# A change to a kernel

A Trainium2 kernel in raw Bass. Each change is traced through the code before it is run; then its result is given, and at the end why.

## The inputs

The reference program's inputs, by name, type and shape:

~~~text
x: float32 [32, 128, 128]
itok_B_0_2: int32 [32]
itok_B_0_7: int32 [32]
fside_BxSxS_0: float32 [32, 128, 128]
itok_B_0_5: int32 [32]
L0_cond_W1: float32 [128, 32]
L0_cond_b1: float32 [32]
L0_cond_v: float32 [32]
L1_cond_weight: float32 [8, 128, 128]
L1_cond_bias: float32 [8, 128]
L2_cond_wi: float32 [5, 128, 512]
L2_cond_wo: float32 [5, 512, 128]
L2_cond_swi: float32 [2, 128, 512]
L2_cond_swo: float32 [2, 512, 128]
L2_cond_g1: float32 [384, 128]
L2_cond_g2: float32 [128, 3]
L3_cond_braak_embed: float32 [6, 128]
~~~

## The kernel

This version passes the check below. Parts that the changes do not touch are left out, as marked.

~~~python
from contextlib import ExitStack
import concourse.bass as bass
from concourse import mybir
F32 = mybir.dt.float32
F32R = mybir.dt.float32r
BF16 = mybir.dt.bfloat16
I32 = mybir.dt.int32
ALU = mybir.AluOpType
ACT = mybir.ActivationFunctionType
AX = mybir.AxisListType.X
GS = 4
NEG = -1e30
class Group:
    def __init__(self, number, slot, turn):
        self.n, self.p, self.turn = number, slot, turn
        self.first = isinstance(number, int) and number == 0
        self.fresh = isinstance(turn, int) and turn == 0
def fixed(n):
    return Group(n, n % 2, n // 2)
def looped(i, off):
    return Group(i * 2 + off, off % 2, i + off // 2)
def build(nc, x, tok_mask, tok_subj, side, tok_stage, w1, b1, v, subj_w, subj_b, wi, wo, swi, swo, g1, g2, embed, out):
    B, S, D = x.shape
    A = w1.shape[1]
    NSUB = subj_w.shape[0]
    NEXP, _, F = wi.shape
    NSTAGE = embed.shape[0]
    NSH = swi.shape[0]
    FC = F // 128
    NG = B // GS
    EX = 1 + NSH
    CH = EX * FC
    NH = 3
    N = GS * S
    assert S == 128 and D == 128 and GS * A == 128 and NG % 2 == 0 and N == 512
    with ExitStack() as ctx:
        def sb(name, shape, dt=F32):
            return ctx.enter_context(nc.sbuf_tensor(name, shape, dt))
        def sem(name):
            return ctx.enter_context(nc.semaphore(name))
# ... lines 41 to 43 left out
        identb = sb("identb", [128, 128], BF16)
        ones = sb("ones", [128, 128])
        masks = sb("masks", [128, NEXP, S], BF16)
        toks = sb("toks", [1, 3, B], I32)
        tokb = sb("tokb", [128, 2, B], I32)
        tokf = sb("tokf", [128, 2, B])
        row_i = sb("row_i", [128, 1], I32)
        row = sb("row", [128, 1])
        is0 = sb("is0", [128, B])
        is1 = sb("is1", [128, B])
        up = sb("up", [128, 1])
        down = sb("down", [128, 1])
        cnt = sb("cnt", [128, B])
# ... lines 57 to 68 stand in the diff
        swi_h = sb("swi_h", [128, NSH, F], F32R)
        swi_l = sb("swi_l", [128, NSH, F], F32R)
        swo_in = sb("swo_in", [128, NSH, FC, D])
        swo_h = sb("swo_h", [128, NSH, FC, D], F32R)
        swo_l = sb("swo_l", [128, NSH, FC, D], F32R)
        g1_sb = sb("g1_sb", [128, EX, D])
        g2_sb = sb("g2_sb", [128, EX])
        x_in = [sb(f"x_in{p}", [128, GS, D]) for p in range(2)]
        mask_in = [sb(f"mask_in{p}", [128, GS, S], BF16) for p in range(2)]
        wsub = [sb(f"wsub{p}", [128, GS, D]) for p in range(2)]
        wi_in = [sb(f"wi_in{p}", [128, GS, F]) for p in range(2)]
        wo_in = [sb(f"wo_in{p}", [128, GS, FC, D]) for p in range(2)]
        side_in = [sb(f"side_in{p}", [128, GS, D]) for p in range(2)]
        emb_in = [sb(f"emb_in{p}", [128, GS, S]) for p in range(2)]
        x2t = [sb(f"x2t{p}", [128, GS, S]) for p in range(2)]
# ... lines 84 to 91 stand in the diff
        rec1 = sb("rec1", [128, GS])
        p1 = sb("p1", [128, GS, S])
        pn = sb("pn", [128, GS, S])
        pnt = sb("pnt", [128, GS, S])
# ... lines 96 to 107 left out
        x3t = sb("x3t", [128, GS, S])
# ... lines 109 to 123 left out
        ld_tok = sems("ld_tok", 3)
        ld_tokb, ld_w1, ld_rows, ld_subj, ld_bias, ld_swi, ld_swo, ld_gate = (
            sem(n) for n in ("ld_tokb", "ld_w1", "ld_rows", "ld_subj", "ld_bias", "ld_swi", "ld_swo",
                             "ld_gate"))
# ... lines 128 to 141 stand in the diff
        h_ps, h_sb, hl_sb, hid_used, eo_sb = (sem(n) for n in ("h_ps", "h_sb", "hl_sb", "hid_used", "eo_sb"))
        g1_ps, gprod_sb, g2_ps, gnmax_sb, gsh_sb, gexp_sb, gsum_sb, grec_sb, gw_sb, x3_sb = (
            sem(n) for n in ("g1_ps", "gprod_sb", "g2_ps", "gnmax_sb", "gsh_sb", "gexp_sb", "gsum_sb", "grec_sb",
                             "gw_sb", "x3_sb"))
        kt_ps, kt_sb, qt_sb, x3n_ps, x3n_sb, at_ps, nmax2_sb, p2_sb, rec2_sb, p2t_ps, p2t_sb, pv_ps, out_rdy = (
            sem(n) for n in ("kt_ps", "kt_sb", "qt_sb", "x3n_ps", "x3n_sb", "at_ps", "nmax2_sb", "p2_sb", "rec2_sb",
                             "p2t_ps", "p2t_sb", "pv_ps", "out_rdy"))
        def flat(t):
            return t[:].rearrange("p b s -> p (b s)")
        def acc_of(g, e):
            return ab[(EX * g.p + e) % 2]
        ALL = slice(0, GS)
        def one(b):
            return slice(b, b + 1)
        def count(samples):
            return samples.stop - samples.start
        def picks(eng, g, row, entries):
            return [eng.value_load(toks[0:1, row, bass.ds(g.n * GS + b, 1)], min_val=0, max_val=entries - 1)
                    for b in range(GS)]
        def front_bank(g):
# ... lines 162 to 167 stand in the diff
            with eng.Fori(0, (NG - 2 - peeled) // 2) as i:
                for u in range(2):
# ... lines 170 to 176 left out
        def _(sp):
            def load_x(g):
                sp.dma_start(x_in[g.p][:], x[bass.ds(g.n * GS, GS)].rearrange("b s d -> s b d")).then_inc(ld_x[g.p], 16)
            def load_mask(g, kinds):
                for b in range(GS):
                    sp.dma_start(mask_in[g.p][:, b, :], masks[:, bass.ds(kinds[b], 1), :]).then_inc(ld_mask[g.p], 16)
            def load_front(g):
                kinds = picks(sp, g, 0, NEXP)
# ... lines 185 to 192 stand in the diff
                    sp.dma_start(wi_in[g.p][:, b, :],
                                 wi[bass.ds(kinds[b], 1)].rearrange("o d f -> d (o f)")).then_inc(ld_wi[g.p], 16)
                for b in range(GS):
                    sp.dma_start(wo_in[g.p][:, b, :, :],
                                 wo[bass.ds(kinds[b], 1)].rearrange("o (c f) d -> f (o c) d", c=FC)).then_inc(ld_wo[g.p], 16)
            def load_side(g):
                if not g.fresh or not isinstance(g.n, int):
                    sp.wait_ge(h_ps, CH * g.n + 1)
                sp.dma_start(side_in[g.p][:],
                             side[bass.ds(g.n * GS, GS)].rearrange("b s d -> s b d")).then_inc(ld_side[g.p], 16)
            def store(g, b, count):
# ... lines 204 to 221 stand in the diff
                load_side(gm)
                if gf is not None and not (isinstance(gf.n, int) and gf.n == NG - 1):
                    load_front(Group(gf.n + 1, 1 - gf.p, gf.turn + gf.p))
                if gb_ is not None:
                    sp.wait_ge(out_rdy, GS * (gb_.n + 1))
# ... lines 227 to 234 left out
        def _(pool):
# ... lines 236 to 239 left out
            pool.wait_ge(pool_set, 4)
            nc.gpsimd.affine_select(out=ident[:], in_=ident[:], compare_op=ALU.not_equal, fill=1.0, base=0,
                                    pattern=[[-1, 128]], channel_multiplier=1).then_inc(ident_set, 1)
            nc.gpsimd.affine_select(out=masks[:, 0, :], in_=masks[:, 0, :], compare_op=ALU.is_ge, fill=NEG, base=0,
                                    pattern=[[-1, S]], channel_multiplier=1).then_inc(masks_set, 1)
            nc.gpsimd.affine_select(out=masks[:, 1, :], in_=masks[:, 1, :], compare_op=ALU.is_ge, fill=NEG, base=0,
                                    pattern=[[1, S]], channel_multiplier=-1).then_inc(masks_set, 1)
# ... lines 247 to 259 stand in the diff
                stages = picks(pool, g, 2, NSTAGE)
                for b in range(GS):
                    pool.dma_start(emb_in[g.p][:, b, :],
                                   embed[bass.ds(stages[b], 1)].to_broadcast([128, S])).then_inc(ld_emb[g.p], 16)
            def split_x2(g):
                pool.wait_ge(x2h_sb, g.n + 1)
                if not g.fresh:
                    pool.wait_ge(h_ps, CH * (g.n - 1))
# ... lines 268 to 274 stand in the diff
            def step(gb_, gm, gf):
                if gf is not None and not gf.fresh:
                    load_wsub(gf)
# ... lines 278 to 310 stand in the diff
                    nc.scalar.activation(p1[:, b, :], front_bank(g)[:, b, :], ACT.Exp, bias=nmax1[:, b:b + 1],
                                         accum_out=sum1[:, b:b + 1]).then_inc(p1_sb, 1)
            def copy_pnt(g):
                act.wait_ge(pnt_ps, g.n + 1)
                nc.scalar.copy(flat(pnt), flat(front_bank(g))).then_inc(pnt_sb, 1)
            def copy_x1(g):
                act.wait_ge(x1_ps, g.n + 1)
                nc.scalar.copy(flat(x1t), flat(front_bank(g))).then_inc(x1_sb, 1)
            def split_x2(g):
                act.wait_ge(x2_sb, g.n + 1)
                if not g.fresh:
                    act.wait_ge(h_ps, CH * (g.n - 1))
                nc.scalar.activation(x2h[g.p][:], flat(x2t[g.p]), ACT.Identity).then_inc(x2h_sb, 1)
# ... lines 324 to 343 left out
            def exp2(g, samples=ALL):
                act.wait_ge(nmax2_sb, GS * g.n + samples.stop)
# ... lines 346 to 348 left out
            def copy_p2t(g, samples=ALL):
                act.wait_ge(p2t_ps, GS * g.n + samples.stop)
                nc.scalar.copy(p2t[:, samples, :], back_bank(g, samples.start)[:, samples, :]
# ... lines 352 to 373 stand in the diff
                    if c % FC == 2 and c > FC:
                        expert_out(gm, c // FC - 1)
                    if gb_ is not None:
# ... lines 377 to 381 left out
                        if c == 7:
                            exp2(gb_)
# ... lines 384 to 397 stand in the diff
                        if c == 7:
                            copy_x1(gf)
                        if c == 9:
                            split_x2(gf)
                expert_out(gm, EX - 1)
            def back(g):
                copy_kt(g)
                gate(g)
# ... lines 406 to 413 stand in the diff
                copy_p2t(g, one(3))
# ... lines 415 to 450 stand in the diff
                nc.vector.tensor_scalar(cnt[:], is0[:], up[:, 0:1], float(S - 1), ALU.mult, ALU.add).then_inc(cnt_set, 1)
                dve.wait_ge(cnt_set, 5)
                nc.vector.scalar_tensor_tensor(out=cnt[:], in0=is1[:], scalar=down[:, 0:1], in1=cnt[:],
                                               op0=ALU.mult, op1=ALU.add).then_inc(cnt_set, 1)
            def subjects():
                for n in range(2):
                    dve.wait_ge(subj_ps, n + 1)
                    half = slice(n * NSUB // 2, (n + 1) * NSUB // 2)
                    nc.vector.tensor_tensor(subj_t[:, half, :], hb[n][:],
                                            ident[:].rearrange("p (o s) -> p o s", o=1).to_broadcast([128, GS, S]),
# ... lines 461 to 466 stand in the diff
            def norm1(g):
                dve.wait_ge(p1_sb, GS * (g.n + 1))
                nc.vector.tensor_tensor(den1[:], sum1[:], cnt[:, bass.ds(g.n * GS, GS)], ALU.mult).then_inc(den1_sb, 1)
                dve.wait_ge(den1_sb, g.n + 1)
                nc.vector.reciprocal(rec1[:], den1[:]).then_inc(rec1_sb, 1)
                dve.wait_ge(rec1_sb, g.n + 1)
# ... lines 473 to 475 left out
            def add_bias(g):
                dve.wait_ge(x2_ps, g.n + 1)
                if not g.fresh:
                    dve.wait_ge(x3_sb, EX * GS * (g.n - 1))
                nc.vector.tensor_tensor(x2t[g.p][:], front_bank(g)[:],
                                        bias[:, bass.ds(g.n * GS, GS)].rearrange("p (b o) -> p b o", o=1)
                                        .to_broadcast([128, GS, S]), ALU.add).then_inc(x2_sb, 1)
# ... lines 483 to 487 left out
            def gate1(g):
                dve.wait_ge(g1_ps, g.n + 1)
                nc.vector.scalar_tensor_tensor(
                    out=gprod[:], in0=gb[:, 0, 0:GS].rearrange("p (b o) -> p b o", o=1).to_broadcast([128, GS, EX]),
                    scalar=0.0, in1=g2_sb[:].rearrange("p (o e) -> p o e", o=1).to_broadcast([128, GS, EX]),
                    op0=ALU.max, op1=ALU.mult).then_inc(gprod_sb, 1)
            def gate2(g):
                dve.wait_ge(g2_ps, g.n + 1)
                logits = gb[:, 1, 0:GS * EX].rearrange("p (b e) -> p b e", e=EX)
                nc.vector.tensor_reduce(gnmax[:], logits, AX, ALU.max, negate=True).then_inc(gnmax_sb, 1)
# ... lines 498 to 504 stand in the diff
                nc.vector.reciprocal(grec[:], gsum[:]).then_inc(grec_sb, 1)
                dve.wait_ge(grec_sb, g.n + 1)
# ... lines 507 to 513 stand in the diff
                        mix(g, b, e, EX * GS * g.n + GS * (e - 1) + b + 1)
            def mix(g, b, e, before):
                if e:
                    dve.wait_ge(x3_sb, before)
                nc.vector.scalar_tensor_tensor(out=x3t[:, b, :], in0=eo[:, e, b, :], scalar=gw[:, b, e:e + 1],
                                               in1=(x3t if e else x2t[g.p])[:, b, :], op0=ALU.mult,
                                               op1=ALU.add).then_inc(x3_sb, 1)
# ... lines 521 to 524 left out
            def norm2(g, samples=ALL):
                dve.wait_ge(p2_sb, GS * g.n + samples.stop)
                nc.vector.reciprocal(rec2[:, samples], sum2[:, samples]).then_inc(rec2_sb, count(samples))
            def result(g, samples=ALL):
                dve.wait_ge(pv_ps, GS * g.n + samples.stop)
                dve.wait_ge(x3n_sb, g.n + 1)
                dve.wait_ge(rec2_sb, GS * g.n + samples.stop)
                for b in range(samples.start, samples.stop):
                    nc.vector.scalar_tensor_tensor(out=out_sb[:, bass.ds(g.n * GS + b, 1), :],
                                                   in0=back_bank(g, b)[:, b, :], scalar=rec2[:, b:b + 1],
# ... lines 535 to 552 stand in the diff
                        hidden_low(gm, c)
                    if gb_ is not None:
                        if c == 1:
# ... lines 556 to 565 stand in the diff
                    if gb_ is not None:
                        if c == 2:
                            gate3(gb_)
                        if c == 6:
# ... lines 570 to 597 stand in the diff
            pipeline(dve, front, step, back)
        @block.tensor
        def _(pe):
            def columns():
                pe.wait_ge(rows_set, 1)
                pe.wait_ge(pool_set, 4)
# ... lines 604 to 606 left out
            def subjects():
                pe.wait_ge(ld_subj, 16)
                for n in range(NSUB):
                    t = nc.tensor.transpose(hb[n // GS][:, n % GS, :], subj_in[:, n, :], ident[:])
                    if n % GS == GS - 1:
                        t.then_inc(subj_ps, 1)
                pe.wait_ge(onehot_set, 1)
                pe.wait_ge(ld_bias, 16)
                pe.wait_ge(cols_set, 1)
                nc.tensor.matmul(gb[:, 0, 0:B], bias_rows[:], onehot[:], start=True, stop=True).then_inc(bias_ps, 1)
            def x_turn(g):
                pe.wait_ge(ld_x[g.p], 16 * (g.turn + 1))
                if not g.fresh:
                    pe.wait_ge(x2_sb, g.n)
                for b in range(GS):
# ... lines 622 to 638 stand in the diff
                    t = nc.tensor.transpose(front_bank(g)[:, b, :], pn[:, b, :], ident[:])
                t.then_inc(pnt_ps, 1)
            def pooled(g):
                pe.wait_ge(pnt_sb, g.n + 1)
                for b in range(GS):
                    m = nc.tensor.matmul(front_bank(g)[:, b, :], x_in[g.p][:, b, :], pnt[:, b, :], start=True, stop=True)
                m.then_inc(x1_ps, 1)
# ... lines 646 to 651 left out
            def hid(g, c):
                e, k = c // FC, c % FC
                cols = slice(k * 128, (k + 1) * 128)
# ... lines 655 to 707 left out
            def key_turn(g):
                pe.wait_ge(ld_side[g.p], 16 * (g.turn + 1))
                for b in range(GS):
# ... lines 711 to 717 stand in the diff
                t.then_inc(x3n_ps, count(samples))
            def scores2(g, samples=ALL):
                pe.wait_ge(qt_sb, GS * g.n + samples.stop)
                if back_bank(g, 0) is kb:
                    pe.wait_ge(x3n_sb, g.n + 1)
                for b in range(samples.start, samples.stop):
                    m = nc.tensor.matmul(back_bank(g, b)[:, b, :], qt[:, b, :], kt[:, b, :], start=True, stop=True)
                m.then_inc(at_ps, count(samples))
            def p2_turn(g, samples=ALL):
                pe.wait_ge(p2_sb, GS * g.n + samples.stop)
                for b in range(samples.start, samples.stop):
                    t = nc.tensor.transpose(back_bank(g, b)[:, b, :], p2[:, b, :], ident[:])
                t.then_inc(p2t_ps, count(samples))
            def attend(g, samples=ALL):
                pe.wait_ge(p2t_sb, GS * g.n + samples.stop)
                for b in range(samples.start, samples.stop):
                    m = nc.tensor.matmul(back_bank(g, b)[:, b, :], p2t[:, b, :], side_in[g.p][:, b, :],
                                         start=True, stop=True)
                m.then_inc(pv_ps, count(samples))
            def front(g):
                h = fixed(1)
# ... lines 739 to 759 stand in the diff
                for c in range(CH + 2):
                    if c == CH and gb_ is not None:
                        attend(gb_)
# ... lines 763 to 766 left out
                    if gb_ is not None:
# ... lines 768 to 774 left out
                        if c == 6:
                            scores2(gb_)
                        if c == 8:
# ... lines 778 to 790 stand in the diff
                        if c == 7:
                            pooled(gf)
                        if c == 8:
                            subject(gf)
            def back(g):
                pe.wait_ge(out_rdy, GS * g.n)
# ... lines 797 to 809 stand in the diff
        "L2_cond_g2", "L3_cond_braak_embed"]
def kernel(**inputs):
# ... lines 812 to 823 left out
~~~

## The check

Each version is built for the chip and then run in the instruction-level simulator with its race detector on. The run must end, and the outputs must be finite and agree with the reference within bounds. A version can fail by a data race, a semaphore race, a deadlock, NaN or inf, wrong values, a read of memory that it has not written, or a refusal by the build. The simulator fills memory that was never written with NaN and refuses most reads of bytes that still belong to an earlier tile.

## Change 1, to the kernel above

~~~diff
--- before.py
+++ after.py
@@ -57,12 +57,18 @@
         onehot = sb("onehot", [NSUB, B])
         bias_rows = sb("bias_rows", [NSUB, D])
         bias = sb("bias", [128, B])
-        w1p = sb("w1p", [128, GS, 128])
         w1_in = sb("w1_in", [128, A])
         rows_in = sb("rows_in", [1, 2, A])
         rows_rep = sb("rows_rep", [1, 2, GS, A])
         cols = sb("cols", [128, 2])
-        vp = sb("vp", [128, GS, 128])
+        w1_h = sb("w1_h", [128, GS, A], F32R)
+        w1_l = sb("w1_l", [128, GS, A], F32R)
+        is_lo = sb("is_lo", [128, 1])
+        v_h = sb("v_h", [128, 1], F32R)
+        v_neg = sb("v_neg", [128, 1])
+        vs = sb("vs", [128, 128], F32R)
+        kind0 = sb("kind0", [128, S], BF16)
+        kind1 = sb("kind1", [128, S], BF16)
         subj_in = sb("subj_in", [128, NSUB, D])
         subj_t = sb("subj_t", [128, NSUB, D])
         swi_in = sb("swi_in", [128, NSH, F])
@@ -84,8 +90,10 @@
         x2h = [sb(f"x2h{p}", [128, N], F32R) for p in range(2)]
         x2l = [sb(f"x2l{p}", [128, N], F32R) for p in range(2)]
         out_sb = sb("out_sb", [128, B, D])
-        xt = sb("xt", [128, GS, S])
-        th = sb("th", [128, S])
+        xt_h = sb("xt_h", [128, N], F32R)
+        xt_l = sb("xt_l", [128, N], F32R)
+        th = sb("th", [128, N])
+        ths = sb("ths", [128, N], F32R)
         nmax1 = sb("nmax1", [128, GS])
         sum1 = sb("sum1", [128, GS])
         den1 = sb("den1", [128, GS])
@@ -128,14 +136,14 @@
         ld_x, ld_mask, ld_wsub, ld_wi, ld_wo, ld_side, ld_emb = (
             sems(n) for n in ("ld_x", "ld_mask", "ld_wsub", "ld_wi", "ld_wo", "ld_side", "ld_emb"))
         st_out = sem("st_out")
-        pool_set, masks_set, ident_set, tok_set, cnt_set, pads_zero, w1p_set, rows_set, cols_ps, cols_set, vp_set = (
-            sem(n) for n in ("pool_set", "masks_set", "ident_set", "tok_set", "cnt_set", "pads_zero", "w1p_set",
-                             "rows_set", "cols_ps", "cols_set", "vp_set"))
-        onehot_set = sem("onehot_set")
+        pool_set, masks_set, ident_set, tok_set, cnt_set, rep_zero, w1_set, rows_set, cols_ps, cols_set, vs_set = (
+            sem(n) for n in ("pool_set", "masks_set", "ident_set", "tok_set", "cnt_set", "rep_zero", "w1_set",
+                             "rows_set", "cols_ps", "cols_set", "vs_set"))
+        onehot_set, kinds_set, mask0_set, lo_set = (sem(n) for n in ("onehot_set", "kinds_set", "mask0_set", "lo_set"))
         bias_ps, bias_set, subj_ps, subj_set, sw_hi, sw_lo = (
             sem(n) for n in ("bias_ps", "bias_set", "subj_ps", "subj_set", "sw_hi", "sw_lo"))
-        xt_ps, xt_sb, z_ps, th_sb, sc_ps, nmax1_sb, p1_sb, den1_sb, rec1_sb, pn_sb = (
-            sem(n) for n in ("xt_ps", "xt_sb", "z_ps", "th_sb", "sc_ps", "nmax1_sb", "p1_sb", "den1_sb", "rec1_sb",
+        xt_ps, xth_sb, xtl_sb, z_ps, th_sb, ths_sb, sc_ps, nmax1_sb, p1_sb, den1_sb, rec1_sb, pn_sb = (
+            sem(n) for n in ("xt_ps", "xth_sb", "xtl_sb", "z_ps", "th_sb", "ths_sb", "sc_ps", "nmax1_sb", "p1_sb", "den1_sb", "rec1_sb",
                              "pn_sb"))
         pnt_ps, pnt_sb, x1_ps, x1_sb, x2_ps, x2_sb, x2h_sb, x2l_sb = (
             sem(n) for n in ("pnt_ps", "pnt_sb", "x1_ps", "x1_sb", "x2_ps", "x2_sb", "x2h_sb", "x2l_sb"))
@@ -162,6 +170,11 @@
             return kb if isinstance(g.n, int) and g.n == 1 else fb
         def back_bank(g, b):
             return (fb, hb[0], hb[1], hb[2])[b] if isinstance(g.n, int) and g.n == NG - 1 else kb
+        def mixed(g, samples):
+            if samples == ALL:
+                return EX * GS * (g.n + 1)
+            b = samples.start
+            return EX * (GS * g.n + b - b % 2) + 2 * (EX - 1) + b % 2 + 1
         def pipeline(eng, front, step, back, peeled=0):
             front(fixed(0))
             step(None, fixed(0), fixed(1))
@@ -185,8 +198,8 @@
                 sp.wait_ge(x2_ps, g.n - 1)
                 load_x(g)
                 load_mask(g, kinds)
-            def load_mid(g, kinds=None):
-                kinds = kinds or picks(sp, g, 0, NEXP)
+            def load_mid(g):
+                kinds = picks(sp, g, 0, NEXP)
                 if not g.fresh:
                     sp.wait_ge(hid_used, CH * (g.n - 2) + FC)
                 for b in range(GS):
@@ -204,18 +217,27 @@
                 sp.dma_start(out[bass.ds(g.n * GS + b, count)].rearrange("b s d -> s b d"),
                              out_sb[:, bass.ds(g.n * GS + b, count), :]).then_inc(st_out, 16)
             def front(g):
-                for n, t in enumerate((tok_mask, tok_subj, tok_stage)):
+                def token_row(n):
+                    t = (tok_mask, tok_subj, tok_stage)[n]
                     sp.dma_start(toks[:, n, :], t.rearrange("(a b) -> a b", a=1)).then_inc(ld_tok[n], 16)
-                    if n == 0:
-                        load_x(g)
+                token_row(0)
+                load_x(g)
+                for n, t in enumerate((tok_mask, tok_subj)):
+                    sp.dma_start(tokb[:, n, :], t.rearrange("(a b) -> a b", a=1).to_broadcast([128, B])).then_inc(ld_tokb, 16)
+                sp.dma_start(w1_in[:], w1).then_inc(ld_w1, 16)
+                for n, t in enumerate((b1, v)):
+                    sp.dma_start(rows_in[:, n, :], t.rearrange("(o a) -> o a", o=1)).then_inc(ld_rows, 16)
                 sp.dma_start(subj_in[:], subj_w.rearrange("s o h -> o s h")).then_inc(ld_subj, 16)
+                token_row(1)
+                load_x(fixed(1))
+                sp.dma_start(bias_rows[:], subj_b).then_inc(ld_bias, 16)
+                token_row(2)
                 sp.wait_ge(ld_tok[0], 16)
-                kinds = picks(sp, g, 0, NEXP)
-                sp.wait_ge(masks_set, 3)
-                load_mask(g, kinds)
-                load_x(fixed(1))
-                load_mid(g, kinds)
-                load_mask(fixed(1), picks(sp, fixed(1), 0, NEXP))
+                load_mid(g)
+                sp.dma_start(swi_in[:], swi.rearrange("e d f -> d e f")).then_inc(ld_swi, 16)
+                sp.dma_start(swo_in[:], swo.rearrange("e (c f) d -> f e c d", c=FC)).then_inc(ld_swo, 16)
+                sp.dma_start(g1_sb[:], g1.rearrange("(c k) d -> k c d", c=EX)).then_inc(ld_gate, 16)
+                sp.dma_start(g2_sb[:], g2).then_inc(ld_gate, 16)
             def step(gb_, gm, gf):
                 if gf is not None:
                     load_mid(gf)
@@ -247,13 +269,10 @@
             nc.gpsimd.affine_select(out=masks[:, 2:NEXP, :], in_=masks[:, 2:NEXP, :], compare_op=ALU.not_equal,
                                     fill=NEG, base=0, pattern=[[0, NEXP - 2], [-1, S]],
                                     channel_multiplier=1).then_inc(masks_set, 1)
-            pool.dma_start(bias_rows[:], subj_b).then_inc(ld_bias, 16)
-            pool.dma_start(swi_in[:], swi.rearrange("e d f -> d e f")).then_inc(ld_swi, 16)
-            pool.dma_start(swo_in[:], swo.rearrange("e (c f) d -> f e c d", c=FC)).then_inc(ld_swo, 16)
-            pool.dma_start(g1_sb[:], g1.rearrange("(c k) d -> k c d", c=EX)).then_inc(ld_gate, 16)
-            pool.dma_start(g2_sb[:], g2).then_inc(ld_gate, 16)
             def load_wsub(g):
                 subjs = picks(pool, g, 1, NSUB)
+                if g.first:
+                    pool.wait_ge(subj_set, 2)
                 for b in range(GS):
                     pool.dma_start(wsub[g.p][:, b, :], subj_t[:, bass.ds(subjs[b], 1), :]).then_inc(ld_wsub[g.p], 16)
             def load_emb(g):
@@ -268,7 +287,7 @@
                 nc.gpsimd.tensor_tensor(x2l[g.p][:], flat(x2t[g.p]), x2h[g.p][:].bitcast(F32),
                                         ALU.subtract).then_inc(x2l_sb, 1)
             def query(g, samples=ALL):
-                pool.wait_ge(x3_sb, EX * (GS * g.n + samples.stop))
+                pool.wait_ge(x3_sb, mixed(g, samples))
                 pool.wait_ge(ld_emb[g.p], 16 * GS * (g.turn + 1))
                 nc.gpsimd.tensor_tensor(qt[:, samples, :], x3t[:, samples, :], emb_in[g.p][:, samples, :],
                                         ALU.add).then_inc(qt_sb, count(samples))
@@ -278,33 +297,27 @@
                 if gb_ is not None:
                     query(gb_)
                 load_emb(gm)
-                if gf is not None and not gf.fresh:
+                if gf is not None:
                     split_x2(gf)
             def front(g):
                 pool.wait_ge(ld_tok[1], 16)
-                pool.wait_ge(ld_tok[2], 16)
-                pool.wait_ge(subj_set, 2)
                 load_wsub(g)
                 load_wsub(fixed(1))
                 split_x2(g)
-                split_x2(fixed(1))
+                pool.wait_ge(ld_tok[2], 16)
             def back(g):
                 for b in range(GS):
                     query(g, one(b))
             pipeline(pool, front, step, back)
         @block.scalar
         def _(act):
-            act.dma_start(w1_in[:], w1).then_inc(ld_w1, 16)
-            for n, t in enumerate((b1, v)):
-                act.dma_start(rows_in[:, n, :], t.rearrange("(o a) -> o a", o=1)).then_inc(ld_rows, 16)
-            for n, t in enumerate((tok_mask, tok_subj)):
-                act.dma_start(tokb[:, n, :], t.rearrange("(a b) -> a b", a=1).to_broadcast([128, B])).then_inc(ld_tokb, 16)
-            def copy_xt(g):
+            def high_xt(g):
                 act.wait_ge(xt_ps, g.n + 1)
-                nc.scalar.copy(flat(xt), flat(front_bank(g))).then_inc(xt_sb, 1)
+                nc.scalar.activation(xt_h[:], flat(front_bank(g)), ACT.Identity).then_inc(xth_sb, 1)
             def tanh(g):
                 act.wait_ge(z_ps, g.n + 1)
-                nc.scalar.activation(th[:], front_bank(g)[:, 0, :], ACT.Tanh, bias=cols[:, 0:1]).then_inc(th_sb, 1)
+                for t in (th, ths):
+                    nc.scalar.activation(t[:], flat(front_bank(g)), ACT.Tanh, bias=cols[:, 0:1]).then_inc(th_sb, 1)
             def exp1(g):
                 act.wait_ge(nmax1_sb, g.n + 1)
                 for b in range(GS):
@@ -352,22 +365,17 @@
                                ).then_inc(p2t_sb, count(samples))
             def front(g):
                 h = fixed(1)
-                copy_xt(g)
+                high_xt(g)
                 act.wait_ge(cols_set, 1)
                 tanh(g)
-                copy_xt(h)
+                high_xt(h)
                 exp1(g)
                 tanh(h)
                 copy_pnt(g)
+                copy_x1(g)
                 exp1(h)
-                copy_x1(g)
+                split_x2(g)
                 copy_pnt(h)
-                split_x2(g)
-                act.wait_ge(ld_swi, 16)
-                nc.scalar.activation(swi_h[:], swi_in[:], ACT.Identity).then_inc(sw_hi, 1)
-                copy_x1(h)
-                act.wait_ge(ld_swo, 16)
-                nc.scalar.activation(swo_h[:], swo_in[:], ACT.Identity).then_inc(sw_hi, 1)
             def step(gb_, gm, gf):
                 for c in range(CH):
                     hidden(gm, c)
@@ -384,14 +392,21 @@
                         if c == 9:
                             copy_p2t(gb_)
                     if gf is not None and gf.fresh:
+                        if c == 0:
+                            act.wait_ge(ld_swi, 16)
+                            nc.scalar.activation(swi_h[:], swi_in[:], ACT.Identity).then_inc(sw_hi, 1)
                         if c == 1:
+                            copy_x1(gf)
+                            act.wait_ge(ld_swo, 16)
+                            nc.scalar.activation(swo_h[:], swo_in[:], ACT.Identity).then_inc(sw_hi, 1)
+                        if c == 3:
                             split_x2(gf)
                     elif gf is not None:
                         if c == 0:
-                            copy_xt(gf)
-                        if c == 1:
+                            high_xt(gf)
+                        if c == 2:
                             tanh(gf)
-                        if c == 3:
+                        if c == 4:
                             exp1(gf)
                         if c == 6:
                             copy_pnt(gf)
@@ -406,8 +421,8 @@
                 exp2(g, one(0))
                 exp2(g, one(1))
                 copy_p2t(g, one(0))
+                copy_p2t(g, one(1))
                 exp2(g, one(2))
-                copy_p2t(g, one(1))
                 exp2(g, one(3))
                 copy_x3n(g)
                 copy_p2t(g, one(2))
@@ -415,36 +430,62 @@
             pipeline(act, front, step, back)
         @block.vector
         def _(dve):
-            def setup():
-                nc.vector.memset(rows_rep[:], 0.0).then_inc(pads_zero, 1)
-                nc.vector.memset(w1p[:], 0.0).then_inc(pads_zero, 1)
-                nc.vector.memset(vp[:], 0.0).then_inc(pads_zero, 1)
+            def setup1():
+                nc.vector.memset(rows_rep[:], 0.0).then_inc(rep_zero, 1)
+                for q in range(4):
+                    nc.vector.memset(is_lo[q * 32:(q + 1) * 32, :], float(q % 2)).then_inc(lo_set, 1)
+                dve.wait_ge(ld_w1, 16)
+                w1_wide = w1_in[:].rearrange("p (o a) -> p o a", o=1).to_broadcast([128, GS, A])
+                nc.vector.tensor_copy(w1_h[:], w1_wide).then_inc(w1_set, 1)
+                dve.wait_ge(w1_set, 1)
+                nc.vector.tensor_tensor(w1_l[:], w1_wide, w1_h[:].bitcast(F32), ALU.subtract).then_inc(w1_set, 1)
                 dve.wait_ge(ld_rows, 32)
-                dve.wait_ge(pads_zero, 3)
+                dve.wait_ge(rep_zero, 1)
                 nc.vector.tensor_tensor(rows_rep[:], rows_rep[:],
                                         rows_in[:].rearrange("o n (u a) -> o n u a", u=1)
                                         .to_broadcast([1, 2, GS, A]), ALU.add).then_inc(rows_set, 1)
-                dve.wait_ge(ld_w1, 16)
-                for b in range(GS):
-                    nc.vector.tensor_copy(w1p[:, b, b * A:(b + 1) * A], w1_in[:]).then_inc(w1p_set, 1)
+            def setup2():
                 dve.wait_ge(cols_ps, 2)
+                dve.wait_ge(lo_set, 4)
                 nc.vector.tensor_copy(cols[:], gb[:, 2, 0:2]).then_inc(cols_set, 1)
                 dve.wait_ge(cols_set, 1)
-                for b in range(GS):
-                    rows = slice(b * A, (b + 1) * A)
-                    nc.vector.tensor_scalar(vp[rows, b, :], vp[rows, b, :], cols[rows, 1:2], None,
-                                            ALU.add).then_inc(vp_set, 1)
+                nc.vector.tensor_copy(v_h[:], cols[:, 1:2]).then_inc(vs_set, 1)
+                dve.wait_ge(vs_set, 1)
+                nc.vector.tensor_scalar(v_neg[0:64, :], v_h[0:64, :].bitcast(F32), -1.0, None,
+                                        ALU.mult).then_inc(vs_set, 1)
+                nc.vector.tensor_tensor(v_neg[64:128, :], v_h[64:128, :].bitcast(F32), cols[64:128, 1:2],
+                                        ALU.subtract).then_inc(vs_set, 1)
+                dve.wait_ge(vs_set, 3)
+                nc.vector.tensor_scalar(vs[:], ones[:], v_neg[:, 0:1], None, ALU.mult).then_inc(vs_set, 1)
                 dve.wait_ge(ident_set, 1)
                 nc.vector.tensor_copy(identb[:], ident[:]).then_inc(ident_set, 1)
+            def kinds():
                 dve.wait_ge(pool_set, 4)
                 nc.vector.tensor_copy(row[:], row_i[:]).then_inc(tok_set, 1)
                 dve.wait_ge(ld_tokb, 32)
                 nc.vector.tensor_copy(tokf[:], tokb[:]).then_inc(tok_set, 1)
+                dve.wait_ge(masks_set, 3)
+                nc.vector.tensor_tensor(kind0[:], masks[:, 0, :], masks[:, 2, :], ALU.subtract).then_inc(kinds_set, 1)
+                nc.vector.tensor_tensor(kind1[:], masks[:, 1, :], masks[:, 2, :], ALU.subtract).then_inc(kinds_set, 1)
                 dve.wait_ge(tok_set, 2)
+                nc.vector.tensor_scalar(is0[:], tokf[:, 0, :], 0.0, None, ALU.is_equal).then_inc(cnt_set, 1)
+                nc.vector.tensor_scalar(is1[:], tokf[:, 0, :], 1.0, None, ALU.is_equal).then_inc(cnt_set, 1)
                 nc.vector.tensor_scalar(onehot[:], tokf[0:NSUB, 1, :], row[0:NSUB, 0:1], None,
                                         ALU.is_equal).then_inc(onehot_set, 1)
-                nc.vector.tensor_scalar(is0[:], tokf[:, 0, :], 0.0, None, ALU.is_equal).then_inc(cnt_set, 1)
-                nc.vector.tensor_scalar(is1[:], tokf[:, 0, :], 1.0, None, ALU.is_equal).then_inc(cnt_set, 1)
+            def make_masks(g):
+                dve.wait_ge(cnt_set, 2)
+                dve.wait_ge(kinds_set, 2)
+                for b in range(GS):
+                    nc.vector.scalar_tensor_tensor(out=mask_in[g.p][:, b, :], in0=kind0[:],
+                                                   scalar=is0[:, g.n * GS + b:g.n * GS + b + 1], in1=masks[:, 2, :],
+                                                   op0=ALU.mult, op1=ALU.add).then_inc(mask0_set, 1)
+                for b in range(GS):
+                    dve.wait_ge(mask0_set, 2 * GS * g.n + b + 1)
+                    nc.vector.scalar_tensor_tensor(out=mask_in[g.p][:, b, :], in0=kind1[:],
+                                                   scalar=is1[:, g.n * GS + b:g.n * GS + b + 1],
+                                                   in1=mask_in[g.p][:, b, :],
+                                                   op0=ALU.mult, op1=ALU.add).then_inc(mask0_set, 1)
+            def counts():
                 nc.vector.tensor_scalar(up[:], row[:], 1.0, float(2 - S), ALU.mult, ALU.add).then_inc(cnt_set, 1)
                 nc.vector.tensor_scalar(down[:], row[:], -1.0, 1.0, ALU.mult, ALU.add).then_inc(cnt_set, 1)
                 dve.wait_ge(cnt_set, 4)
@@ -461,6 +502,14 @@
                                             ALU.add).then_inc(subj_set, 1)
                 dve.wait_ge(bias_ps, 1)
                 nc.vector.tensor_copy(bias[:], gb[:, 0, 0:B]).then_inc(bias_set, 1)
+            def low_xt(g):
+                dve.wait_ge(xth_sb, g.n + 1)
+                nc.vector.tensor_tensor(xt_l[:], flat(front_bank(g)), xt_h[:].bitcast(F32),
+                                        ALU.subtract).then_inc(xtl_sb, 1)
+            def stack_tanh(g):
+                dve.wait_ge(th_sb, 2 * (g.n + 1))
+                nc.vector.scalar_tensor_tensor(out=ths[:], in0=ths[:].bitcast(F32), scalar=is_lo[:, 0:1], in1=th[:],
+                                               op0=ALU.mult, op1=ALU.subtract).then_inc(ths_sb, 1)
             def max1(g):
                 dve.wait_ge(sc_ps, g.n + 1)
                 nc.vector.tensor_reduce(nmax1[:], front_bank(g)[:], AX, ALU.max, negate=True).then_inc(nmax1_sb, 1)
@@ -498,7 +547,7 @@
                 dve.wait_ge(gnmax_sb, g.n + 1)
                 nc.vector.tensor_tensor(gsh[:], logits, gnmax[:].rearrange("p (b o) -> p b o", o=1)
                                         .to_broadcast([128, GS, EX]), ALU.add).then_inc(gsh_sb, 1)
-            def gate3(g, mixed=True):
+            def gate3(g, mixes=True):
                 dve.wait_ge(gexp_sb, g.n + 1)
                 nc.vector.tensor_reduce(gsum[:], gexp[:], AX, ALU.add).then_inc(gsum_sb, 1)
                 dve.wait_ge(gsum_sb, g.n + 1)
@@ -507,7 +556,7 @@
                 nc.vector.tensor_tensor(gw[:], gexp[:], grec[:].rearrange("p (b o) -> p b o", o=1)
                                         .to_broadcast([128, GS, EX]), ALU.mult).then_inc(gw_sb, 1)
                 dve.wait_ge(gw_sb, g.n + 1)
-                if not mixed:
+                if not mixes:
                     return
                 for e in range(EX):
                     for b in range(GS):
@@ -535,18 +584,22 @@
                                                    in1=x3n[:, b, :], op0=ALU.mult, op1=ALU.add).then_inc(out_rdy, 1)
             def front(g):
                 h = fixed(1)
-                setup()
+                setup1()
+                kinds()
+                setup2()
+                low_xt(g)
+                make_masks(g)
+                stack_tanh(g)
+                subjects()
+                counts()
+                low_xt(h)
                 max1(g)
+                make_masks(h)
                 norm1(g)
-                subjects()
+                stack_tanh(h)
                 max1(h)
+                add_bias(g)
                 norm1(h)
-                add_bias(g)
-                dve.wait_ge(sw_hi, 1)
-                nc.vector.tensor_tensor(swi_l[:], swi_in[:], swi_h[:].bitcast(F32), ALU.subtract).then_inc(sw_lo, 1)
-                add_bias(h)
-                dve.wait_ge(sw_hi, 2)
-                nc.vector.tensor_tensor(swo_l[:], swo_in[:], swo_h[:].bitcast(F32), ALU.subtract).then_inc(sw_lo, 1)
             def step(gb_, gm, gf):
                 for c in range(CH):
                     if c >= FC:
@@ -556,10 +609,22 @@
                             gate1(gb_)
                         if c == 2:
                             gate2(gb_)
-                    if gf is not None and not gf.fresh:
+                    if gf is not None and gf.fresh:
+                        if c == 0:
+                            dve.wait_ge(sw_hi, 1)
+                            nc.vector.tensor_tensor(swi_l[:], swi_in[:], swi_h[:].bitcast(F32),
+                                                    ALU.subtract).then_inc(sw_lo, 1)
                         if c == 2:
-                            max1(gf)
-                        if c == 4:
+                            add_bias(gf)
+                            dve.wait_ge(sw_hi, 2)
+                            nc.vector.tensor_tensor(swo_l[:], swo_in[:], swo_h[:].bitcast(F32),
+                                                    ALU.subtract).then_inc(sw_lo, 1)
+                    elif gf is not None:
+                        if c == 0:
+                            low_xt(gf)
+                        if c == 2:
+                            stack_tanh(gf)
+                        if c == 5:
                             norm1(gf)
                         if c == 8:
                             add_bias(gf)
@@ -570,28 +635,31 @@
                             max2(gb_)
                         if c == 8:
                             norm2(gb_)
+                    if gf is not None and not gf.fresh and c == 3:
+                        max1(gf)
                 if gb_ is not None:
                     result(gb_)
             def back(g):
-                def shares(b):
-                    for e in range(EX):
-                        mix(g, b, e, EX * (GS * g.n + b) + e)
+                def shares(b, experts):
+                    for e in experts:
+                        for i in (b, b + 1):
+                            mix(g, i, e, EX * (GS * g.n + b) + 2 * (e - 1) + i - b + 1)
                 gate1(g)
                 gate2(g)
-                gate3(g, mixed=False)
-                shares(0)
-                shares(1)
+                gate3(g, mixes=False)
+                shares(0, range(EX))
+                shares(2, range(1))
                 max2(g, one(0))
-                shares(2)
+                shares(2, range(1, 2))
                 max2(g, one(1))
-                shares(3)
+                shares(2, range(2, EX))
                 norm2(g, one(0))
+                norm2(g, one(1))
                 max2(g, one(2))
-                norm2(g, one(1))
                 max2(g, one(3))
                 result(g, one(0))
+                result(g, one(1))
                 norm2(g, one(2))
-                result(g, one(1))
                 norm2(g, one(3))
                 result(g, one(2))
                 result(g, one(3))
@@ -622,17 +690,19 @@
                     t = nc.tensor.transpose(front_bank(g)[:, b, :], x_in[g.p][:, b, :], ident[:])
                 t.then_inc(xt_ps, 1)
             def z(g):
-                pe.wait_ge(xt_sb, g.n + 1)
-                for b in range(GS):
-                    m = nc.tensor.matmul(front_bank(g)[:, 0, :], w1p[:, b, :], xt[:, b, :], start=b == 0, stop=b == GS - 1)
-                m.then_inc(z_ps, 1)
+                pe.wait_ge(xtl_sb, g.n + 1)
+                zb, wh, wl = flat(front_bank(g)), w1_h[:].rearrange("p b a -> p (b a)"), w1_l[:].rearrange("p b a -> p (b a)")
+                nc.tensor.matmul(zb, wh, xt_h[:], start=True, stop=False)
+                nc.tensor.matmul(zb, wl, xt_h[:], start=False, stop=False)
+                nc.tensor.matmul(zb, wh, xt_l[:], start=False, stop=True).then_inc(z_ps, 1)
             def scores1(g):
-                pe.wait_ge(th_sb, g.n + 1)
-                pe.wait_ge(ld_mask[g.p], 16 * GS * (g.turn + 1))
-                for b in range(GS):
-                    nc.tensor.matmul(front_bank(g)[:, b, :], identb[:], mask_in[g.p][:, b, :], start=True, stop=False)
-                    m = nc.tensor.matmul(front_bank(g)[:, b, :], vp[:, b, :], th[:], start=False, stop=True)
-                m.then_inc(sc_ps, 1)
+                pe.wait_ge(ths_sb, g.n + 1)
+                if g.fresh:
+                    pe.wait_ge(mask0_set, 2 * GS * (g.n + 1))
+                else:
+                    pe.wait_ge(ld_mask[g.p], 16 * GS * g.turn)
+                nc.tensor.matmul(flat(front_bank(g)), identb[:], flat(mask_in[g.p]), start=True, stop=False)
+                nc.tensor.matmul(flat(front_bank(g)), vs[:], ths[:], start=False, stop=True).then_inc(sc_ps, 1)
             def pn_turn(g):
                 pe.wait_ge(pn_sb, GS * (g.n + 1))
                 for b in range(GS):
@@ -711,7 +781,7 @@
                     t = nc.tensor.transpose(kb[:, b, :], side_in[g.p][:, b, :], ident[:])
                 t.then_inc(kt_ps, 1)
             def x3_turn(g, samples=ALL):
-                pe.wait_ge(x3_sb, EX * (GS * g.n + samples.stop))
+                pe.wait_ge(x3_sb, mixed(g, samples))
                 pe.wait_ge(kt_sb, g.n + 1)
                 for b in range(samples.start, samples.stop):
                     t = nc.tensor.transpose(kb[:, b, :], x3t[:, b, :], ident[:])
@@ -739,21 +809,20 @@
                 pe.wait_ge(ident_set, 1)
                 x_turn(g)
                 columns()
-                pe.wait_ge(w1p_set, GS)
+                pe.wait_ge(w1_set, 2)
                 z(g)
+                subjects()
                 x_turn(h)
-                pe.wait_ge(vp_set, GS)
+                pe.wait_ge(vs_set, 4)
                 pe.wait_ge(ident_set, 2)
                 scores1(g)
-                subjects()
                 z(h)
                 pn_turn(g)
+                pooled(g)
                 scores1(h)
-                pooled(g)
-                pn_turn(h)
                 pe.wait_ge(bias_set, 1)
                 subject(g)
-                pooled(h)
+                pn_turn(h)
                 pe.wait_ge(subj_set, 2)
                 pe.wait_ge(ld_gate, 32)
             def step(gb_, gm, gf):
@@ -778,13 +847,15 @@
                             p2_turn(gb_)
                     if gf is not None and gf.fresh:
                         if c == 0:
+                            pooled(gf)
+                        if c == 1:
                             subject(gf)
                     elif gf is not None:
                         if c == 0:
                             x_turn(gf)
-                        if c == 1:
+                        if c == 2:
                             z(gf)
-                        if c == 2:
+                        if c == 3:
                             scores1(gf)
                         if c == 6:
                             pn_turn(gf)
@@ -797,13 +868,20 @@
                 key_turn(g)
                 gate1(g)
                 gate2(g)
-                for b in range(GS + 2):
-                    if b < GS:
-                        x3_turn(g, one(b))
-                        scores2(g, one(b))
-                    if b >= 2:
-                        p2_turn(g, one(b - 2))
-                        attend(g, one(b - 2))
+                for b in (0, 2):
+                    for i in (b, b + 1):
+                        x3_turn(g, one(i))
+                        scores2(g, one(i))
+                    if b == 0:
+                        p2_turn(g, one(0))
+                        p2_turn(g, one(1))
+                    else:
+                        for i in (0, 1):
+                            attend(g, one(i))
+                for i in (2, 3):
+                    p2_turn(g, one(i))
+                for i in (2, 3):
+                    attend(g, one(i))
             pipeline(pe, front, step, back)
 _INS = ["x", "itok_B_0_2", "itok_B_0_7", "fside_BxSxS_0", "itok_B_0_5", "L0_cond_W1", "L0_cond_b1", "L0_cond_v",
         "L1_cond_weight", "L1_cond_bias", "L2_cond_wi", "L2_cond_wo", "L2_cond_swi", "L2_cond_swo", "L2_cond_g1",
~~~

### Trace

1. Hunks in order.
 - Buffers: `w1p`, `vp`, `xt` leave. `w1_h/w1_l`, `is_lo`, `v_h`, `v_neg`, `vs`, `kind0/kind1`, `xt_h/xt_l`, a wider `th`, and `ths` arrive, roughly 3.6 KiB net per partition.
 - Semaphores: `rep_zero`, `w1_set`, `vs_set`, `kinds_set`, `mask0_set`, `lo_set`, `xth_sb`, `xtl_sb`, `ths_sb`.
 - `mixed()` gives `x3_sb` thresholds.
 - SP: `load_mid` signature, constant loads moved to SP, no mask DMAs for groups 0 and 1.
 - Pool: `subj_set` wait inside `load_wsub`, `split_x2(1)` moved into the step.
 - ACT: `high_xt`, double `tanh`, `swi_h/swo_h` moved into step 0, `back` reordered.
 - DVE: `setup1`, `kinds`, `setup2`, `make_masks`, `counts`, `low_xt`, `stack_tanh`; new step slots; paired shares in `back`.
 - PE: three-matmul `z`, two-matmul `scores1`, reordered front, step and back.

2. Does the stacked algebra give v·tanh? GS*A = 128 makes A = 32. `w1_h` replicates W1 four times, so z holds four copies of the hidden rows by 512 tokens in one 2 KiB bank. `is_lo` is 0,1,0,1 by quadrant, so `ths*is_lo - th` gives -hi, -lo, -hi, -lo. `v_neg` is -v_h on partitions 0–63 and v_h - v = -v_lo on 64–127. The sum is hi·v_h + lo·v_h + hi·v_lo + lo·v_lo. Signs agree and every product appears once. All `vs` columns are equal, so each output partition carries the token score.

3. Are the setup bytes ready? `w1_h` is waited by `w1_set` 1 before the subtraction, and PE waits 2. `v_h` raises `vs_set` to 1, two `v_neg` halves to 3, `vs` to 4; PE waits 4. `ones` comes from Pool, and `kinds()` waits `pool_set` 4 before `setup2()`; `columns()` relies on the same count. The half starting at 64 has both tensor inputs on that partition. `is_lo` has `lo_set` 4. `identb` raises `ident_set` to 2, as PE expects. Closed.

4. Masks for groups 0 and 1. `kind0 = masks0 - masks2`: on the diagonal 0-NEG, and adding NEG back gives exactly 0, since both are the same bf16 value. With `is0` = 0 the product is a finite zero. For g=0 the first pass raises `mask0_set` to 4, the second waits 1..4 and ends at 8; PE waits 8. For g=1 the waits are 9..12 and the end is 16. VectorE is strict FIFO as the Trainium skill's PSUM page states, so second-pass increments cannot stand in for first-pass ones.

5. The SP `masks_set` wait is gone. Does the first mask DMA, for g=2, read unordered masks? `sp.wait_ge(x2_ps, 1)` follows subject(0), after scores1(0), after `mask0_set` 8, after DVE waited `masks_set` 3. That also orders the overwrite of `mask_in[0]`. The count is then 16*4*1 = 64, matching `16 * GS * g.turn` at turn 1.

6. Are single-buffered operands overwritten early? `high_xt(1)` waits `xt_ps` 2; x_turn(1) follows z(0), which waited `xtl_sb` 1. `low_xt(1)` inherits this through `xth_sb` 2. `tanh(1)` waits `z_ps` 2; z(1) follows scores1(0), which waited `ths_sb` 1, so `th` and `ths` are free. The Trainium skill's tensor page says matmuls complete in program order. For middle groups z is c=2 and scores1 c=3, so the same chain holds. `th_sb` is 2 per group, waited as 2(g+1).

7. PSUM banks: high_xt, then low_xt, then z are chained by `xth_sb` and `xtl_sb`. Both tanh reads precede scores1 through `th_sb` and `ths_sb`. Both scores1 matmuls stay in one bank, the first with start. Closed.

8. Front deadlock walk. PE: x_turn0, columns, z0, subjects, x_turn1, scores0, z1, pn0, pooled0, scores1(1), subject0, pn1. DVE sets rows and onehot before low_xt0, and cols before subjects are needed. DVE low_xt1 needs ACT high_xt1, after tanh0. norm1(0) needs exp1(0), before tanh1. scores1(1) needs stack_tanh1, after norm1(0). add_bias(0) needs subject0, which needs the Pool copy after `subj_set` 2. pn1 needs norm1(1), after add_bias(0). No cycle. `norm1(0)` reads `cnt` after max1(0) made the exp possible, and counts() precedes max1.

9. Reuse in that order: `pn` is rewritten after scores1(1), which follows pn_turn(0); `pnt` after pn_turn(1), which follows pooled(0); `x1t` after pooled(1), which follows subject(0); `nmax1` after `p1_sb` 4.

10. Step 0: PE pooled(1) at c=0, ACT copy_x1(1) at c=1, PE subject(1) at c=1, DVE add_bias(1) at c=2, ACT split at c=3, Pool split last. SW splits: ACT c=0 and c=1, DVE c=0 and c=2. PE's waits for `sw_lo` are among the omitted lines; shared experts start at c=FC, so the printed timing serves a wait placed there.

11. Could middle steps cycle? DVE c=2 is gate2, stack_tanh, gate3. stack_tanh needs ACT tanh c=2 and PE z c=2, which needs DVE low_xt c=0. max1 at c=3 needs scores1 at c=3. Exact gate and x3-copy slots on PE and ACT are omitted. Before the change max1 preceded gate3 at c=2, so a PE x3_turn ahead of z was already impossible; the ACT copy slot stays unseen.

12. `kb` reuse: group 1's front now reads it in step 0. `x_turn(2)` waits `x2_sb` 2, and back work on kb starts in the next step; the omitted key_turn slot follows step 0's matmuls, and its wait is not printed.

13. Moved WAR: load_wsub(3) follows Pool split_x2(1), which implies `x2_ps` 2. load_wsub(2) follows split_x2(0). Token rows 1 and 2 have their waits before use.

14. Back counts with EX=3, for example: pair 0 runs e0b0, e0b1, e1b0, e1b1, e2b0, e2b1. Sample 0 ends at 5, sample 1 at 6; `mixed` yields 5, 6, then 11, 12. `mix` waits base+1 and base+2 for e=1, base+3 and base+4 for e=2. Correct.

15. Back order: max2(0), max2(1) need scores 0,1; p2_turn 0,1 need exp 0,1; scores 2,3 come next and need all pair-2 shares, which DVE issues before max2(2). exp2(3) precedes copy_x3n; results come after. No cycle, and each sample has its own bank.

16. Weighing: no fault is found in printed lines. The riskiest new access is the `ths` overwrite by tanh, closed by `act.wait_ge(z_ps, g.n + 1)` with z behind scores1 on PE. Residual doubt is a cycle through omitted slots in step 0 or the middle steps. The forecast is a pass.

Verdict before the run: it passes the check (chance of passing: 80 in 100).

### Result

The version passed the check.

## Why change 1 passed

A near version failed with a data race:

~~~text
RaceCondition: Single-core race (core 0)
READ(x3t) without proper synchronization with prior op WRITE(x3t) which is DVE instruction #369, but this READ is only synchronized with DVE instructions through #367.
Prior Instruction I-2467 : DVE TensorScalarPtr wait:S[x3_sb]>=87 out=[dt.float32@x3t_set:[[512, 128], [1, 128]]] in=[dt.float32@eo_set+1024:[[1536, 128], [1, 128]], dt.float32@gw_set+2:[[12, 128], [1, 1]], dt.float32@x3t_set:[[512, 128], [1, 128]]] op0=AluOpType.mult reverse0=False op1=AluOpType.add reverse1=False apply_transpose=False is_tensor_scalar_addr=False is_scalar_tensor_tensor=True is_tensor_tensor_scan=False negate_second_output=False  update:S[x3_sb]++1
[cut]
~~~

From that version to this one:

~~~diff
--- before.py
+++ after.py
@@ -171,4 +171,9 @@
         def back_bank(g, b):
             return (fb, hb[0], hb[1], hb[2])[b] if isinstance(g.n, int) and g.n == NG - 1 else kb
+        def mixed(g, samples):
+            if samples == ALL:
+                return EX * GS * (g.n + 1)
+            b = samples.start
+            return EX * (GS * g.n + b - b % 2) + 2 * (EX - 1) + b % 2 + 1
         def pipeline(eng, front, step, back, peeled=0):
             front(fixed(0))
@@ -283,5 +288,5 @@
                                         ALU.subtract).then_inc(x2l_sb, 1)
             def query(g, samples=ALL):
-                pool.wait_ge(x3_sb, EX * (GS * g.n + samples.stop))
+                pool.wait_ge(x3_sb, mixed(g, samples))
                 pool.wait_ge(ld_emb[g.p], 16 * GS * (g.turn + 1))
                 nc.gpsimd.tensor_tensor(qt[:, samples, :], x3t[:, samples, :], emb_in[g.p][:, samples, :],
@@ -543,5 +548,5 @@
                 nc.vector.tensor_tensor(gsh[:], logits, gnmax[:].rearrange("p (b o) -> p b o", o=1)
                                         .to_broadcast([128, GS, EX]), ALU.add).then_inc(gsh_sb, 1)
-            def gate3(g, mixed=True):
+            def gate3(g, mixes=True):
                 dve.wait_ge(gexp_sb, g.n + 1)
                 nc.vector.tensor_reduce(gsum[:], gexp[:], AX, ALU.add).then_inc(gsum_sb, 1)
@@ -552,5 +557,5 @@
                                         .to_broadcast([128, GS, EX]), ALU.mult).then_inc(gw_sb, 1)
                 dve.wait_ge(gw_sb, g.n + 1)
-                if not mixed:
+                if not mixes:
                     return
                 for e in range(EX):
@@ -642,5 +647,5 @@
                 gate1(g)
                 gate2(g)
-                gate3(g, mixed=False)
+                gate3(g, mixes=False)
                 shares(0, range(EX))
                 shares(2, range(1))
@@ -777,5 +782,5 @@
                 t.then_inc(kt_ps, 1)
             def x3_turn(g, samples=ALL):
-                pe.wait_ge(x3_sb, EX * (GS * g.n + samples.stop))
+                pe.wait_ge(x3_sb, mixed(g, samples))
                 pe.wait_ge(kt_sb, g.n + 1)
                 for b in range(samples.start, samples.stop):
~~~

The place where this could most easily break is the count at which a reader may take a sample of `x3t` in `back`. With EX = 3 (strides 1536 and 12 in the message) and base 84 (g.n = 7), the first pair in `shares` increments `x3_sb` in the order e0b0 85, e0b1 86, e1b0 87, e1b1 88, e2b0 89, e2b1 90.

Sample 0 is finished at 89. `mixed` returns `EX * (GS * g.n + b - b % 2) + 2 * (EX - 1) + b % 2 + 1` = 84 + 4 + 0 + 1 = 89. Samples 1, 2 and 3 give 90, 95 and 96.

The near version kept `EX * (GS * g.n + samples.stop)`, which gives 87, 90, 93 and 96. That is right for one sample at a time, but two short for samples 0 and 2 of a pair. Its message names the write with `wait:S[x3_sb]>=87`, `eo_set+1024` and `gw_set+2`. That is expert 2 of sample 0, the increment to 89. A reader held only to 87 is ordered through #367, not #369. The message is cut before the reader: likely `query` or `x3_turn`, since both used the short count.

The rule is from the code and the message: a wait must reach the increment of the last write it relies on.

On a chip. No chip run of this version is shown, and a pass in the simulator leaves that open.

The trace in hindsight. Step 14 decided it: `Sample 0 ends at 5, sample 1 at 6` and `mixed` `yields 5, 6, then 11, 12` recount to 89, 90, 95 and 96.

Two false steps. Step 1, `roughly 3.6 KiB net`: the tensors add 10252 bytes and remove 6656, so 3596 bytes, about 3.5 KiB. Step 12, `its wait is not printed`: `key_turn` is printed and waits only on `ld_side`; what is left out is its slot.

Steps 10, 11 and 12 rested on left-out lines: the `sw_lo` waits, the gate and x3-copy slots, and the `key_turn` slot. The pass settles the doubts about a cycle and about `kb` for the simulator only. Step 16 ranked the `ths` overwrite as riskiest, while the near run shows that the `x3_sb` thresholds were at least as easy to miss.

To carry over. When a change interleaves accumulations that share one counting semaphore, list the increments in their new order and check each reader's threshold against the last write of its own sample.
